# A change to a kernel

A Trainium2 kernel in raw Bass. Each change is traced through the code before it is run; then its result is given, and at the end why.

## The inputs

From the reference program:

~~~python
kernel_name = 'mk_conv_attn_hybrid_d2_conv_nchw128_r2_43427f'
~~~

The reference program's inputs, by name, type and shape:

~~~text
x: float32 [16, 64, 32, 32]
L0_conv_w_i2s: float32 [128, 64]
L0_conv_w_left: float32 [128, 32, 2]
L0_conv_b_left: float32 [128]
L0_conv_w_right: float32 [128, 32, 2]
L0_conv_b_right: float32 [128]
L0_conv_w_skip: float32 [64, 32]
L0_conv_b_skip: float32 [64]
L1_attn_W_in: float32 [64, 256]
L1_attn_W_delta: float32 [128, 128]
L1_attn_W_B: float32 [128, 128]
L1_attn_W_C: float32 [128, 128]
L1_attn_W_out: float32 [128, 64]
L1_attn_A: float32 [128, 128]
L1_attn_D: float32 [128]
L1_ffn_gate_w: float32 [32, 64]
L1_ffn_gate_b: float32 [32]
L1_ffn_weight1: float32 [32, 65, 256]
L1_ffn_weight2: float32 [32, 257, 64]
~~~

## The kernel

This version passes the check below. Parts that the changes do not touch are left out, as marked.

~~~python
from contextlib import ExitStack
import concourse.bass as bass
from concourse import mybir
F32 = mybir.dt.float32
BF16 = mybir.dt.bfloat16
ALU = mybir.AluOpType
ACT = mybir.ActivationFunctionType
AX = mybir.AxisListType
BATCH = 16
CH = 64
SIDE = 32
LEN = SIDE * SIDE
FEAT = CH // 2
STEPS = SIDE
INNER = 128
STATE = 128
EXPERTS = 32
TOPK = 8
HIDDEN = 256
# ... lines 20 to 250 stand in the diff
TERMS = 8
FOLD = 4
WIDTH = INNER // FOLD
TILES = BANK // 128
def pipelined(eng, *pieces):
    depth = max(behind for behind, _ in pieces)
    lead = (depth + 1) // 2 * 2
    def single_slot(n):
        for behind, piece in pieces:
            if 0 <= n - behind < BATCH:
                piece(n - behind, (n - behind) % 2, (n - behind) // 2)
    for n in range(lead):
        single_slot(n)
    with eng.Fori(lead // 2, BATCH // 2) as turn:
        for parity in range(2):
            for behind, piece in pieces:
                i, its_turn = (parity - behind) % 2, turn + (parity - behind) // 2
                piece(its_turn * 2 + i, i, its_turn)
    for n in range(BATCH, BATCH + depth):
# ... lines 270 to 276 stand in the diff
def scan_phase(nc, delta_dram, input_dram, readout_dram, a_t, selectors, y_dram):
    held["scan"] = dict(a_t=a_t)
def gate_phase(nc, y_dram, z_dram, x1_dram, w_out, mean_w, identity, gate_w, gate_b, x2_dram, normed_dram, logit_dram):
    def scratch(name, shape, dt=F32):
        return nc.dram_tensor(name, shape, dt, kind="Internal").ap()
    rates = scratch("rates_dram", (BATCH, INNER, TERMS, LEN), BF16)
    steps = scratch("steps_dram", (BATCH, LEN, TERMS * INNER), BF16)
    tokens = scratch("tokens_dram", (BATCH, LEN, TERMS * STATE), BF16)
# ... lines 285 to 290 stand in the diff
               decays_dram=decays, y_dram=y, **held["scan"])
    build_gate(nc, y, z_dram, x1_dram, w_out, mean_w, identity, gate_w, gate_b, x2_dram, normed_dram, logit_dram)
def build_project(nc, x1_dram, w_in, w_delta, w_b, w_c, mean_w, readout_dram, z_dram, identity,
                  rates_dram, steps_dram, tokens_dram):
    with ExitStack() as ctx:
        def sb(name, shape, dt=F32):
            return ctx.enter_context(nc.sbuf_tensor(name, shape, dt))
        sem = Semaphores(nc, ctx, "proj")
        win = sb("win", [128, CHUNKS, 2 * INNER])
        wdelta, wc, wmean = sb("wdelta", [INNER, INNER]), sb("wc", [INNER, INNER]), sb("wmean", [128, 128])
        wtok = sb("wtok", [INNER, 3, 128])
        eps = sb("eps", [128, 1])
        x = [sb(f"px{i}", [128, BANK]) for i in range(2)]
        centred, square, std = sb("centred", [128, BANK]), sb("square", [128, BANK]), sb("std", [128, BANK])
        normed = [sb(f"normed{i}", [128, BANK]) for i in range(2)]
        xs = [[sb(f"xs{i}{c}", [INNER, BANK]) for c in range(CHUNKS)] for i in range(2)]
        z = [[sb(f"z{i}{c}", [INNER, BANK]) for c in range(CHUNKS)] for i in range(2)]
        readout = [[sb(f"readout{i}{c}", [INNER, BANK]) for c in range(CHUNKS)] for i in range(2)]
        parts = [[sb(f"parts{i}{c}", [INNER, SPLITS, BANK], BF16) for c in range(CHUNKS)] for i in range(2)]
        rest = [[sb(f"rest{i}{c}", [INNER, BANK]) for c in range(CHUNKS)] for i in range(2)]
        both = [sb(f"both{i}", [128, 2, 128]) for i in range(2)]
        left = [sb(f"left{i}", [128, 2, 128]) for i in range(2)]
        steps = [sb(f"steps{c}", [128, TILES, SPLITS, INNER], BF16) for c in range(CHUNKS)]
        tokens = [sb(f"tokens{c}", [128, TILES, TERMS, STATE], BF16) for c in range(CHUNKS)]
        def ps(name):
            return ctx.enter_context(nc.psum_tensor(name, [128, BANK], F32))
# ... lines 317 to 319 left out
        weights_in, eps_set = sem("weights_in"), sem("eps_set")
        x_in = [sem(f"x_in{i}") for i in range(2)]
# ... lines 322 to 327 left out
        out_ready, part1_ready, rest1_ready, part2_ready, part3_ready = (
            sem("out_ready"), sem("part1"), sem("rest1"), sem("part2"), sem("part3"))
        readout_ready = sem("readout")
        tok_ready, both_ready, enter_ready, tok1_ready, left_ready, tok2_ready, tok3_ready = (
            sem("tok"), sem("both"), sem("enter"), sem("tok1"), sem("left"), sem("tok2"), sem("tok3"))
        STORES = 2 + SPLITS
        TOK_STORES = 1 + SPLITS
        WEIGHTS = 6 + CHUNKS
        block = ctx.enter_context(nc.Block())
        @block.sync
        def _(sp):
            for s in sem.made:
                sp.sem_inc(s, START)
            for d, s in ((wdelta, w_delta), (wc, w_c), (wmean, mean_w)):
                sp.dma_start(d[:, :], s).then_inc(weights_in, DMA)
            for k, s in enumerate((w_delta, identity, w_b)):
                sp.dma_start(wtok[:, k, :], s).then_inc(weights_in, DMA)
            for c in range(CHUNKS):
                sp.dma_start(win[:, c, :], w_in[c, :, :]).then_inc(weights_in, DMA)
            def load(b, i, turn):
                sp.wait_ge(centred_ready, START + turn * 2)
                for c in range(CHUNKS):
                    sp.dma_start(x[i][CH * c:CH * c + CH, :],
                                 x1_dram[bass.ds(b, 1), :, BANK * c:BANK * c + BANK].rearrange("b c l -> (b c) l")
                                 ).then_inc(x_in[i], DMA)
            def store(b, i, turn):
                for c in range(CHUNKS):
                    n = b * CHUNKS + c
                    sp.wait_ge(z_ready, START + n + 1)
                    sp.dma_start(z_dram[bass.ds(n, 1), :, :].rearrange("n p l -> (n p) l"), z[i][c][:, :]
                                 ).then_inc(stored[i], DMA)
                    sp.wait_ge(readout_ready, START + n + 1)
                    dst = readout_dram[bass.ds(b, 1), :, BANK * c:BANK * c + BANK]
                    sp.dma_start(dst.rearrange("b n l -> (b n) l"), readout[i][c][:, :]).then_inc(stored[i], DMA)
                    sp.wait_ge(part3_ready, START + n + 1)
                    for a in range(SPLITS):
                        dst = rates_dram[bass.ds(b, 1), :, SPLITS * a:SPLITS * a + terms_of(a), BANK * c:BANK * c + BANK]
                        sp.dma_start(dst.rearrange("b d e l -> (b d) e l"), parts[i][c][:, 0:terms_of(a), :]
                                     ).then_inc(stored[i], DMA)
                    sp.wait_ge(tok3_ready, START + (n + 1) * TILES)
                    for a in range(SPLITS):
                        dst = steps_dram[bass.ds(b, 1), BANK * c:BANK * c + BANK,
                                         SPLITS * INNER * a:SPLITS * INNER * a + terms_of(a) * INNER]
                        sp.dma_start(dst.rearrange("b (k t) e -> (b t) k e", t=128),
                                     steps[c][:, :, 0:terms_of(a), :].rearrange("p k e d -> p k (e d)")
                                     ).then_inc(tok_stored[c], DMA)
                    sp.dma_start(tokens_dram[bass.ds(b, 1), BANK * c:BANK * c + BANK, :].rearrange(
# ... lines 375 to 382 left out
        def _(pe):
            pe.wait_ge(weights_in, START + WEIGHTS * DMA)
            def mean(b, i, turn):
                pe.wait_ge(x_in[i], START + (turn + 1) * CHUNKS * DMA)
# ... lines 387 to 417 left out
        def _(act):
            act.wait_ge(eps_set, START + 1)
            def deviation(b, i, turn):
                act.wait_ge(var_ready, START + b + 1)
                act.wait_ge(normed_ready, START + b)
                act.activation(std[:, :], var_ps[:, :], ACT.Sqrt, bias=eps[:, :]).then_inc(std_ready, 1)
            def move_in(b, i, turn):
                for c in range(CHUNKS):
# ... lines 426 to 428 left out
                    act.copy(xs[i][c][:, :], xs_ps[:, :]).then_inc(xs_ready, 1)
                    act.copy(z[i][c][:, :], z_ps[:, :]).then_inc(z_ready, 1)
            def move_out(b, i, turn):
                for c in range(CHUNKS):
                    act.wait_ge(out_ready, START + b * CHUNKS + c + 1)
                    act.copy(parts[i][c][:, 0, :], delta_ps[:, :]).then_inc(part1_ready, 1)
                    act.copy(readout[i][c][:, :], c_ps[:, :]).then_inc(readout_ready, 1)
                for c in range(CHUNKS):
                    act.wait_ge(rest1_ready, START + b * CHUNKS + c + 1)
                    act.copy(parts[i][c][:, 1, :], rest[i][c][:, :]).then_inc(part2_ready, 1)
            def token_parts(c, k, a, tile, ready):
                act.copy(steps[c][:, k, a, :], tile[:, 0, :])
                act.copy(tokens[c][:, k, SPLITS * a:SPLITS * a + SPLITS, :],
                         tile[:, 1:2, :].broadcast_to([128, SPLITS, STATE])).then_inc(ready, 1)
            def move_tokens(b, i, turn):
                for m in range(CHUNKS * TILES + 1):
                    q = b * CHUNKS * TILES + m
                    if m < CHUNKS * TILES:
                        act.wait_ge(tok_ready, START + q + 1)
                        act.wait_ge(left_ready, START + q - 1)
                        act.copy(both[m % 2][:, :, :].rearrange("p k n -> p (k n)"), tok_ps[m % 2][:, 0:2 * 128]
# ... lines 450 to 459 left out
        def _(pool):
            pool.memset(eps[:, :], 1e-5).then_inc(eps_set, 1)
            def squares(b, i, turn):
                pool.wait_ge(centred_ready, START + b + 1)
                pool.wait_ge(var_ready, START + b)
                pool.tensor_tensor(square[:, :], centred[:, :], centred[:, :], ALU.mult).then_inc(square_ready, 1)
            def last_token_parts(b, i, turn):
                for m in range(CHUNKS * TILES):
                    c, k = m // TILES, m % TILES
                    pool.wait_ge(tok2_ready, START + b * CHUNKS * TILES + m + 1)
                    pool.tensor_tensor(steps[c][:, k, 2, :], left[m % 2][:, 0, :], steps[c][:, k, 1, :], ALU.subtract)
                    n = terms_of(2)
                    pool.tensor_tensor(tokens[c][:, k, TERMS - n:TERMS, :],
                                       left[m % 2][:, 1:2, :].broadcast_to([128, n, STATE]),
                                       tokens[c][:, k, SPLITS:SPLITS + n, :], ALU.subtract).then_inc(tok3_ready, 1)
            pipelined(pool, (0, squares), (2, last_token_parts))
        @block.vector
        def _(dve):
            def centre(b, i, turn):
                dve.wait_ge(mean_ready, START + b + 1)
                dve.wait_ge(normed_ready, START + b)
                dve.tensor_tensor(centred[:, :], x[i][:, :], mean_ps[:, :], ALU.subtract).then_inc(centred_ready, 1)
            def normalise(b, i, turn):
# ... lines 483 to 485 left out
                dve.tensor_tensor(normed[i][:, :], centred[:, :], std[:, :], ALU.mult).then_inc(normed_ready, 1)
            def rest_of_delta(b, i, turn):
                for c in range(CHUNKS):
                    n = b * CHUNKS + c
                    dve.wait_ge(out_ready, START + n + 1)
                    dve.wait_ge(part1_ready, START + n + 1)
                    dve.wait_ge(stored[i], START + turn * CHUNKS * STORES * DMA)
                    dve.tensor_tensor(rest[i][c][:, :], delta_ps[:, :], parts[i][c][:, 0, :],
                                      ALU.subtract).then_inc(rest1_ready, 1)
# ... lines 495 to 516 left out
HEADS = 16
GROUPS = INNER // HEADS
# ... lines 519 to 521 left out
LAST = LEN - CROWD * FULL
CPB = CROWD + 1
UPB = CPB * GROUPS
REACH = 32
# ... lines 526 to 528 left out
BLOCK = 128 // TERMS
BLOCKS = SPAN // BLOCK
QUAD = 4
# ... lines 532 to 534 left out
def build_scan(nc, readout_dram, a_t, identity, rates_dram, steps_dram, tokens_dram, decays_dram, y_dram):
    with ExitStack() as ctx:
        def sb(name, shape, dt=F32):
            return ctx.enter_context(nc.sbuf_tensor(name, shape, dt))
        sem = Semaphores(nc, ctx, "scan")
        SETS = 3
# ... lines 541 to 548 left out
        steps = [sb(f"s_steps{s}", [128, blocks[s], BLOCK, INNER], BF16) for s in range(SETS)]
# ... lines 550 to 564 left out
        rate_ps = [ctx.enter_context(nc.psum_tensor(f"rate_ps{h}", [STATE, HEADS // 2, SPAN], F32)) for h in range(2)]
        y_ps = [ctx.enter_context(nc.psum_tensor(f"y_ps{h}", [128, BANK], F32)) for h in range(2)]
        consts_in, decays_out, decays_in = sem("consts_in"), sem("decays_out"), sem("decays_in")
        pool_zeroed, vector_zeroed, y_zeroed = sem("pool_zeroed"), sem("vector_zeroed"), sem("y_zeroed")
# ... lines 569 to 579 left out
        passed = sem("passed")
        block = ctx.enter_context(nc.Block())
        LOADS = BLOCK + 1
# ... lines 583 to 591 left out
        def units_to(b, c):
            return SCAN0 + b * UPB + c * GROUPS
# ... lines 594 to 597 left out
        def following(b, u):
# ... lines 599 to 604 left out
        def _(sp):
# ... lines 606 to 617 left out
            src = decays_dram.rearrange("(g h) e n -> (h e) g n", g=GROUPS)
            for q in range(QUARTERS):
                sp.dma_start(decays[32 * q:32 * q + 32, :, q, :], src[32 * q:32 * q + 32, :, :]).then_inc(decays_in, DMA)
            def load(b, c):
# ... lines 622 to 625 left out
                src = rates_dram[bass.ds(b, 1), :, :, t0:t0 + n].rearrange("b (g h) e l -> (b h e) g l", g=GROUPS)
# ... lines 627 to 629 left out
                src = tokens_dram[bass.ds(b, 1), t0:t0 + n, :].rearrange(
                    "b (k t) (e n) -> (b t e) k n", t=BLOCK, e=TERMS)
                sp.dma_start(tokens[s][:, :, :], src).then_inc(enter_in[s], DMA)
                for t in range(BLOCK):
                    src = steps_dram[bass.ds(b, 1), t0 + t:t0 + n:BLOCK, :].rearrange(
# ... lines 635 to 638 left out
                src = readout_dram[bass.ds(b, 1), :, t0:t0 + n].rearrange("b n l -> (b n) l")
                sp.dma_start(readout[s][:, 0:n], src).then_inc(readout_in[s], DMA)
            def store_y(b, q):
                sp.wait_ge(y_moved, SCAN0 + b * SHEETS + q + 1)
                sp.sem_inc(passed, 1)
                for r in range(QUAD):
                    dst = y_dram[bass.ds(b, 1), q, r::QUAD, :].rearrange("b p d -> (b p) d")
# ... lines 646 to 667 left out
        def _(pe):
# ... lines 669 to 674 left out
            def exponents(b, c, g):
# ... lines 676 to 678 left out
                if c < CROWD:
                    for h in range(2):
                        pe.wait_ge(decay_ready, halves_to(b, c) + g * 2 + h - 1)
                        for q in range(2):
                            mm = pe.matmul(rate_ps[h][:, QUAD * q:QUAD * q + QUAD, :], decays[:, g, 2 * h + q, :],
                                           wide[s][:, g, :, :], start=True, stop=True)
                        mm.then_inc(rate_ready, 1)
                else:
                    pe.wait_ge(decay_ready, halves_to(b, c) + g - 1)
                    for q in range(QUARTERS):
                        out = rate_ps[g % 2][:, :, :].rearrange("p h l -> p (h l)")[:, QUAD * LAST * q:QUAD * LAST * (q + 1)]
                        mm = pe.matmul(out.rearrange("p (h l) -> p h l", l=LAST), decays[:, g, q, :],
                                       wide[s][:, g, :, :], start=True, stop=True)
                    mm.then_inc(rate_ready, 1)
            def enters(b, c, g, i):
# ... lines 694 to 697 left out
                if c < CROWD:
                    for k in range(BLOCKS):
                        n = min(BLOCK, FULL - BLOCK * k)
                        for h in range(2):
                            d, half = HEADS * g + HEADS // 2 * h, HEADS // 2
                            out = enter_ps[i][:, half * h:half * h + half, 1 + BLOCK * k:1 + BLOCK * k + n]
                            mm = pe.matmul(out.rearrange("p h l -> p l h"), tokens[s][0:n * TERMS, k, :],
                                           steps[s][0:n * TERMS, k, 0:n, d:d + half], start=True, stop=True)
                else:
                    out = enter_ps[i][:, :, :].rearrange("p h l -> p (h l)")[:, 0:HEADS * (LAST + 1)]
                    out = out.rearrange("p (h l) -> p h l", h=HEADS)[:, :, 1:]
                    mm = pe.matmul(out.rearrange("p h l -> p l h"), tokens[s][:, 0, :],
                                   steps[s][:, 0, :, HEADS * g:HEADS * g + HEADS], start=True, stop=True)
                mm.then_inc(enter_ready, 1)
            def contract(b, c, g):
# ... lines 713 to 720 left out
                for j in range(4):
                    k = n // 4 * j + row
                    at = REACH * k + REACH - QUAD - REACH // 2 * (c % 2) - QUAD * row
                    steps_of = room[s][:, EDGE + 1 + QUAD * k:EDGE + 1 + QUAD * k + INNER * span[s]]
                    mm = pe.matmul(y_ps[q % 2][32 * j:32 * j + REACH, :].rearrange("p (r d) -> p d r", r=QUAD),
# ... lines 726 to 869 left out
def build_gate(nc, y_dram, z_dram, x1_dram, w_out, mean_w, identity, gate_w, gate_b, x2_dram, normed_dram, logit_dram):
    TOKENS = 2 * FULL
    PIECES = ((0, 4, TOKENS), (4, 4, TOKENS), (8, 1, LAST))
    with ExitStack() as ctx:
        def sb(name, shape, dt=F32):
            return ctx.enter_context(nc.sbuf_tensor(name, shape, dt))
        def ps(name, rows=128):
            return ctx.enter_context(nc.psum_tensor(name, [rows, BANK], F32))
        sem = Semaphores(nc, ctx, "gate")
# ... lines 879 to 883 left out
        x1 = [sb(f"g_x1{i}", [128, BANK]) for i in range(2)]
# ... lines 885 to 895 left out
        weights_in, eps_set, placed = sem("weights_in"), sem("eps_set"), sem("placed")
# ... lines 897 to 905 left out
        LOADS = 2 + CHUNKS
        passed = sem("passed")
# ... lines 908 to 980 left out
            def gate_values(b, i, turn):
                act.wait_ge(loaded[i], START + (turn + 1) * LOADS * DMA)
                act.wait_ge(gated_ready, START + b * len(PIECES))
                act.activation(swish[:, :].rearrange("p (c l) -> p c l", c=CHUNKS), z[i][:, :, :], ACT.Silu
                               ).then_inc(swish_ready, 1)
# ... lines 986 to 1037 left out
def expert_phase(nc, logit_dram, normed_dram, x2_dram, identity, weight1, weight2, expert_dram, out_dram):
    TILES = LEN // 128
    ROWS1 = CH + 1
    DUOS = BATCH // 2
    with ExitStack() as ctx:
        def sb(name, shape, dt=F32):
            return ctx.enter_context(nc.sbuf_tensor(name, shape, dt))
        sem = Semaphores(nc, ctx, "expert")
# ... lines 1046 to 1067 left out
        chosen_ps = ctx.enter_context(nc.psum_tensor("chosen_ps", [128, TILES, 128], F32))
        normed_ps = ctx.enter_context(nc.psum_tensor("normed_ps", [128, TILES, CH], F32))
        pooled_ps = ctx.enter_context(nc.psum_tensor("pooled_ps", [CH, BANK], F32))
        work_ps = ctx.enter_context(nc.psum_tensor("work_ps", [128, 4, BANK], F32))
        turned_ps = [normed_ps[:, :, :], work_ps[:, 3, :].rearrange("p (t c) -> p t c", c=CH)]
        consts_in, weights_in, ones_set, spread_zeroed = (
            sem("consts_in"), sem("weights_in"), sem("ones_set"), sem("spread_zeroed"))
# ... lines 1075 to 1275 left out
    for side in ("left", "right"):
# ... lines 1277 to 1279 left out
        rows = np.zeros((128, CH), f32)
        at = FEAT if side == "left" else 0
# ... lines 1282 to 1297 left out
        np.tile(np.eye(WIDTH, dtype=f32)[:, :, None], (SPLITS, 1, STATE)),
# ... lines 1299 to 1306 left out
    x1 = scratch("x1_dram", (BATCH, CH, LEN))
# ... lines 1308 to 1324 left out
~~~

## The check

Each version is built for the chip and then run in the instruction-level simulator with its race detector on. The run must end, and the outputs must be finite and agree with the reference within bounds. A version can fail by a data race, a semaphore race, a deadlock, NaN or inf, wrong values, a read of memory that it has not written, or a refusal by the build. The simulator fills memory that was never written with NaN and refuses most reads of bytes that still belong to an earlier tile. The race detector takes semaphore waits and drains, with what follows from them, as order. Queue order serves between TensorE's matmuls and transposes, except in the row-tile case below; on another engine it does not order a compute instruction's write after an earlier compute instruction's read, whatever the distance. It also counts as data races, when nothing orders them, two engines on one PSUM bank and 32-partition quadrant, reads included; two matmuls from different row tiles of one tiling mode into one bank and quadrant; and two Pool instructions in which different Q7 cores both read or both write the same 16 partitions, the cores being counted from each operand's start partition. A wait on an engine's compute instruction covers its earlier compute instructions. Most reads of SBUF or PSUM bytes last written under another tensor's name are refused, padding included.

## Change 1, to the kernel above

~~~diff
--- before.py
+++ after.py
@@ -20,231 +20,368 @@
 BANK = 512
 DMA = 16
 START = 16
-OUT_RING = 4
+OUT_RING = 2
 GROUP = 4
 PITCH = SIDE + 1
 IMG = SIDE * PITCH
-MARGIN = 2
-RW = MARGIN + IMG + 2
 GATE_RING = 4
 STREAMS = 4
 ROUNDS = BATCH // (2 * GROUP)
 CHUNKS = LEN // BANK
 CROWS = BANK // SIDE
 CIMG = CROWS * PITCH
+X_RING = 4
+FRONT = PITCH + 3
+FIELD_PARTS = 3
 class Semaphores:
     def __init__(self, nc, ctx, phase):
         self.nc, self.ctx, self.phase, self.made = nc, ctx, phase, []
     def __call__(self, name):
         self.made.append(self.ctx.enter_context(self.nc.semaphore(f"{self.phase}_{name}")))
         return self.made[-1]
+held = {}
 def conv_phase(nc, x_pad, w_left, w_right, bias_left, bias_right, w_skip_left, w_skip_right, b_skip, x1_dram):
+    held["conv"] = dict(x_pad=x_pad, w_left=w_left, w_right=w_right, bias_left=bias_left, bias_right=bias_right,
+                        w_skip_left=w_skip_left, w_skip_right=w_skip_right, b_skip=b_skip, x1_dram=x1_dram)
+def build_conv(nc, x_pad, w_left, w_right, bias_left, bias_right, w_skip_left, w_skip_right, b_skip, x1_dram, identity):
     with ExitStack() as ctx:
         def sb(name, shape, dt=F32):
             return ctx.enter_context(nc.sbuf_tensor(name, shape, dt))
         sem = Semaphores(nc, ctx, "conv")
-        rows = [sb(f"rows{s}", [128, GROUP, RW]) for s in range(STREAMS)]
+        IMAGES = 2 * GROUP
+        rows = sb("rows", [128, GROUP, FRONT + IMG + 2])
         feat = [sb(f"feat{s}", [128, IMG]) for s in range(STREAMS)]
         cell = [sb(f"cell{s}", [128, LEN]) for s in range(STREAMS)]
         gates = [sb(f"gates{i}", [128, 4, BANK]) for i in range(GATE_RING)]
-        forgot = [sb(f"forgot{c}", [128, BANK]) for c in range(CHUNKS)]
-        entered = [sb(f"entered{c}", [128, BANK]) for c in range(CHUNKS)]
-        squashed = [sb(f"squashed{c}", [128, BANK]) for c in range(CHUNKS)]
-        weights = [sb("weights_left", [128, 128]), sb("weights_right", [128, 128])]
-        biases = [sb("biases_left", [128, 4]), sb("biases_right", [128, 4])]
-        skip_w = [sb("skip_w_left", [128, CH]), sb("skip_w_right", [128, CH])]
+        squashed = [sb(f"squashed{i}", [128, BANK]) for i in range(2)]
+        fields = sb("fields", [128, IMAGES, 4, LEN], BF16)
+        parts = [sb(f"field_parts{i}", [128, FIELD_PARTS, LEN], BF16) for i in range(2)]
+        x = [sb(f"x_{i}", [128, IMG]) for i in range(X_RING)]
+        x1 = [sb(f"x1_{i}", [128, BANK]) for i in range(OUT_RING)]
+        weights, x_weights = sb("weights", [128, 2, 128]), sb("x_weights", [128, 128])
+        field_w = [sb("field_w_left", [128, 4, FEAT], BF16), sb("field_w_right", [128, 4, FEAT], BF16)]
+        eye = sb("eye", [FIELD_PARTS * FEAT, FEAT])
+        bias, bias_rest = sb("bias", [1, 2, FEAT, 4]), sb("bias_rest", [1, 2, 4, FEAT])
+        bias_parts = sb("bias_parts", [1, FIELD_PARTS, 2, 4, FEAT], BF16)
+        skip_w = [sb(f"skip_w{s}", [128, CH]) for s in range(STREAMS)]
         skip_b = sb("skip_b", [128, 1])
-        x1 = [sb(f"x1_{i}", [128, BANK]) for i in range(OUT_RING)]
-        pre = [ctx.enter_context(nc.psum_tensor(f"pre{c}", [128, 4, BANK], F32)) for c in range(CHUNKS)]
-        weights_in, zeroed, state_zeroed = sem("weights_in"), sem("zeroed"), sem("state_zeroed")
-        x_in = [sem(f"x_in{s}") for s in range(STREAMS)]
+        pre = [[ctx.enter_context(nc.psum_tensor(f"pre{side}{j}", [128, 2, BANK], F32)) for j in range(2)]
+               for side in range(2)]
+        banks = [pre[i % 2][i // 2] for i in range(4)]
+        weights_in, bias_in, bias_step = sem("weights_in"), sem("bias_in"), sem("bias_step")
+        pool_zeroed, vector_zeroed = sem("pool_zeroed"), sem("vector_zeroed")
+        x_in = [sem(f"x_in{i}") for i in range(X_RING)]
+        fields_summed, part1_ready, rest_ready, part2_ready, part3_ready = (
+            sem("fields_summed"), sem("part1_ready"), sem("rest_ready"), sem("part2_ready"), sem("part3_ready"))
+        fields_in = [sem(f"fields_in{i}") for i in range(2)]
         pre_ready, gates_ready, forgot_ready, entered_ready = (
             sem("pre_ready"), sem("gates_ready"), sem("forgot_ready"), sem("entered_ready"))
         cell_ready, squashed_ready, feat_ready = sem("cell_ready"), sem("squashed_ready"), sem("feat_ready")
-        rows_in = [sem(f"rows_in{s}") for s in range(STREAMS)]
+        rows_in = [sem(f"rows_in{h}") for h in range(2)]
         skip_ready, x1_ready = sem("skip_ready"), sem("x1_ready")
         x1_out = [sem(f"x1_out{i}") for i in range(OUT_RING)]
         passed = sem("passed")
         block = ctx.enter_context(nc.Block())
-        def side(s):
-            return s // 2
-        def half(s):
-            return s % 2
-        SLOTS = STREAMS * CHUNKS
-        SKIPS = 2 * GROUP * CHUNKS
+        UNITS = 2 * CHUNKS
+        SKIPS = IMAGES * CHUNKS
+        LOADS = 2 * IMAGES // X_RING
+        PAIR = ((2, 3), (0, 1))
+        SHIFT = ((PITCH + 1, 1), (PITCH - 1, -1))
+        MOVES = 2 * GROUP
+        WEIGHTS = 2 * STREAMS + 2 + STREAMS + FIELD_PARTS
+        FIELD_MOVES = 4 * FIELD_PARTS
         def image(tile, at):
             return tile[..., at:at + CIMG].rearrange("p (h w) -> p h w", w=PITCH)[:, :, 0:SIDE]
-        above = [(PITCH + 1, IMG - PITCH - 1), (PITCH - 1, IMG - PITCH + 1)]
-        same = [(1, IMG), (-1, IMG)]
-        MOVES = 2 * GROUP
+        def flat(tile):
+            return tile.rearrange("p c l -> p (c l)")
+        def stream(side, h):
+            return 2 * side + h
+        def ring(p, side):
+            return p % 2 * 2 + side
+        def units_to(r, t, p):
+            return (r * STEPS + t) * UNITS + p
         @block.sync
         def _(sp):
             for s in sem.made:
                 sp.sem_inc(s, START)
-            for d, s in ((weights[0], w_left), (weights[1], w_right), (biases[0], bias_left),
-                         (biases[1], bias_right), (skip_w[0], w_skip_left), (skip_w[1], w_skip_right)):
-                sp.dma_start(d[:, :], s).then_inc(weights_in, DMA)
+            for side, b in ((0, bias_left), (1, bias_right)):
+                sp.dma_start(bias[:, side, :, :], b[0:FEAT, :].rearrange("(o c) g -> o c g", o=1)).then_inc(bias_in, DMA)
+            for side, w in ((0, w_left), (1, w_right)):
+                for h in range(2):
+                    at = FEAT * stream(side, h)
+                    for part in range(2):
+                        sp.dma_start(weights[at:at + FEAT, part, :], w[FEAT * part:FEAT * part + FEAT, :]
+                                     ).then_inc(weights_in, DMA)
+            sp.dma_start(x_weights[CH:128, :], w_left[CH:128, :]).then_inc(weights_in, DMA)
             sp.dma_start(skip_b[CH:128, :], b_skip).then_inc(weights_in, DMA)
-            sp.wait_ge(zeroed, START + 2)
+            sp.wait_ge(vector_zeroed, START + 1)
+            for side, w in ((0, w_skip_left[FEAT:CH, :]), (1, w_skip_right[0:FEAT, :])):
+                for h in range(2):
+                    at = FEAT * stream(side, h)
+                    sp.dma_start(skip_w[stream(side, h)][at:at + FEAT, :], w).then_inc(weights_in, DMA)
+            for p in range(FIELD_PARTS):
+                sp.dma_start(eye[FEAT * p:FEAT * p + FEAT, :], identity[0:FEAT, 0:FEAT]).then_inc(weights_in, DMA)
+            def load_x(r, n):
+                i = n % IMAGES
+                src = x_pad[bass.ds(r * IMAGES + i, 1), :, :].rearrange("q c p -> (q c) p")
+                sp.dma_start(x[n % X_RING][CH:128, :], src).then_inc(x_in[n % X_RING], DMA)
+            def set_bias_rows():
+                sp.wait_ge(bias_step, START + 4)
+                for side in range(2):
+                    for p in range(FIELD_PARTS):
+                        at = FIELD_PARTS * FEAT + p
+                        sp.dma_start(field_w[side][at:at + 1, :, :], bias_parts[:, p, side, :, :]).then_inc(weights_in, DMA)
             with sp.Fori(0, ROUNDS) as r:
-                for s in (0, 2, 1, 3):
-                    sp.wait_ge(x1_ready, START + r * SKIPS - (1 - half(s)) * SKIPS // 2)
-                    src = x_pad[bass.ds((r * 2 + half(s)) * GROUP, GROUP), :, :].rearrange("q c p -> c q p")
-                    sp.dma_start(rows[s][CH:128, :, MARGIN:MARGIN + IMG], src).then_inc(x_in[s], DMA)
+                sp.wait_ge(x1_ready, START + r * SKIPS)
+                sp.sem_inc(passed, 1)
+                for n in range(X_RING):
+                    load_x(r, n)
+                for i in range(IMAGES):
+                    sp.wait_ge(part3_ready, START + r * IMAGES + i + 1)
+                    sp.sem_inc(passed, 1)
+                    for g in range(2):
+                        for p in range(FIELD_PARTS):
+                            sp.dma_start(fields[FEAT * p:FEAT * p + FEAT, i, g, :],
+                                         parts[i % 2][FEAT * g:FEAT * g + FEAT, p, :]).then_inc(fields_in[i % 2], DMA)
+                    load_x(r, i + X_RING)
+                    if i == 0:
+                        set_bias_rows()
                 with sp.Fori(0, STEPS) as t:
-                    for s in range(STREAMS):
-                        sp.wait_ge(feat_ready, START + (r * STEPS + t) * SLOTS + CHUNKS * (s + 1))
-                        for q in range(GROUP):
-                            for part, (to, n) in ((0, above[side(s)]), (1, same[side(s)])):
-                                sp.dma_start(rows[s][32 * part:32 * part + 32, q, MARGIN + to:MARGIN + to + n],
-                                             feat[s][32 * q:32 * q + 32, 0:n]).then_inc(rows_in[s], DMA)
+                    for h in range(2):
+                        for side in range(2):
+                            s = stream(side, h)
+                            sp.wait_ge(feat_ready, START + 2 * units_to(r, t, CHUNKS * h + CHUNKS - 1) + side + 1)
+                            for q in range(GROUP):
+                                sp.dma_start(rows[FEAT * s:FEAT * s + FEAT, q, FRONT:FRONT + IMG],
+                                             feat[s][FEAT * q:FEAT * q + FEAT, :]).then_inc(rows_in[h], DMA)
                 for k in range(SKIPS):
-                    h, q, c = k // (GROUP * CHUNKS), k // CHUNKS % GROUP, k % CHUNKS
+                    i, c = k // CHUNKS, k % CHUNKS
                     sp.wait_ge(x1_ready, START + r * SKIPS + k + 1)
-                    dst = x1_dram[bass.ds((r * 2 + h) * GROUP + q, 1), :, BANK * c:BANK * c + BANK]
+                    dst = x1_dram[bass.ds(r * IMAGES + i, 1), :, BANK * c:BANK * c + BANK]
                     sp.dma_start(dst.rearrange("b c l -> (b c) l"), x1[k % OUT_RING][CH:128, :]
                                  ).then_inc(x1_out[k % OUT_RING], DMA)
+                    if c == CHUNKS - 1 and i + X_RING < IMAGES:
+                        load_x(r, IMAGES + i + X_RING)
             for i in range(OUT_RING):
                 sp.wait_ge(x1_out[i], START + ROUNDS * SKIPS // OUT_RING * DMA)
         @block.tensor
         def _(pe):
-            pe.wait_ge(weights_in, START + 7 * DMA)
+            pe.wait_ge(weights_in, START + WEIGHTS * DMA)
             with pe.Fori(0, ROUNDS) as r:
-                pe.wait_ge(state_zeroed, START + (r + 1) * 2)
+                pe.wait_ge(x1_ready, START + r * SKIPS)
+                pe.sem_inc(passed, 1)
+                for i in range(IMAGES):
+                    pe.wait_ge(x_in[i % X_RING], START + (r * LOADS + i // X_RING + 1) * DMA)
+                    pe.wait_ge(rest_ready, START + r * IMAGES + i - 3)
+                    for c in range(CHUNKS):
+                        mm = pe.matmul(banks[i % 4][:, c, :], x_weights[CH:128, :], image(x[i % X_RING][CH:128, :], CIMG * c),
+                                       start=True, stop=True)
+                    mm.then_inc(fields_summed, 1)
+                pe.wait_ge(weights_in, START + (WEIGHTS + 2 * FIELD_PARTS) * DMA)
+                pe.wait_ge(vector_zeroed, START + 2)
+                pe.wait_ge(pool_zeroed, START + r + 2)
+                pe.wait_ge(rest_ready, START + (r + 1) * IMAGES)
                 pe.sem_inc(passed, 1)
                 with pe.Fori(0, STEPS) as t:
-                    for s in range(STREAMS):
-                        pe.wait_ge(rows_in[s], START + (r * STEPS + t) * MOVES * DMA)
-                        pe.wait_ge(x_in[s], START + (r + 1) * DMA)
-                        for c in range(CHUNKS):
-                            k = s * CHUNKS + c
-                            pe.wait_ge(gates_ready, START + (r * STEPS + t) * SLOTS + k - CHUNKS + 1)
-                            for g in range(4):
-                                for q in range(GROUP):
-                                    mm = pe.matmul(pre[c][32 * q:32 * q + 32, g, :],
-                                                   weights[side(s)][:, 32 * g:32 * g + 32],
-                                                   image(rows[s][:, q, :], MARGIN + CIMG * c),
-                                                   start=True, stop=True)
-                            mm.then_inc(pre_ready, 1)
-                pe.wait_ge(gates_ready, START + (r + 1) * STEPS * SLOTS)
+                    for p in range(UNITS):
+                        h, c = p // CHUNKS, p % CHUNKS
+                        for j in range(2):
+                            pe.wait_ge(gates_ready, START + 4 * units_to(r, t, p) - 2 + 2 * j)
+                            if c == 0 and j == 0:
+                                for i in range(2):
+                                    pe.wait_ge(fields_in[i], START + (r * 4 + 2 * h + 2) * FIELD_MOVES * DMA)
+                            for side in range(2):
+                                for k, g in enumerate(PAIR[j]):
+                                    for q in range(GROUP):
+                                        pe.matmul(pre[side][j][FEAT * q:FEAT * q + FEAT, k, :], field_w[side][:, g, :],
+                                                  fields[:, GROUP * h + q, g, BANK * c:BANK * c + BANK],
+                                                  start=True, stop=False)
+                            if j == 0:
+                                pe.wait_ge(rows_in[h], START + (r * STEPS + t) * MOVES * DMA)
+                                pe.sem_inc(passed, 1)
+                            for k, g in enumerate(PAIR[j]):
+                                for part in range(2):
+                                    for q in range(GROUP):
+                                        for side in range(2):
+                                            at = FEAT * stream(side, h)
+                                            mm = pe.matmul(pre[side][j][FEAT * q:FEAT * q + FEAT, k, :],
+                                                           weights[at:at + FEAT, part, FEAT * g:FEAT * g + FEAT],
+                                                           image(rows[at:at + FEAT, q, :], FRONT + CIMG * c - SHIFT[side][part]),
+                                                           start=False, stop=part == 1)
+                                            if k == 1 and part == 1 and q == GROUP - 1:
+                                                mm.then_inc(pre_ready, 1)
+                pe.wait_ge(gates_ready, START + 4 * units_to(r + 1, 0, 0))
                 for k in range(SKIPS):
                     h, q, c = k // (GROUP * CHUNKS), k // CHUNKS % GROUP, k % CHUNKS
-                    if q == 0 and c == 0:
-                        for s in (h, 2 + h):
-                            pe.wait_ge(rows_in[s], START + (r + 1) * STEPS * MOVES * DMA)
+                    if k == 0:
+                        for moved in rows_in:
+                            pe.wait_ge(moved, START + (r + 1) * STEPS * MOVES * DMA)
                     if k >= 4:
                         pe.wait_ge(x1_ready, START + r * SKIPS + k - 3)
-                    out = pre[k // 2 % 2][CH:128, k % 2, :]
-                    pe.matmul(out, skip_w[0][:, :], image(rows[h][:, q, :], MARGIN + 1 + CIMG * c),
+                    out = banks[k % 4][CH:128, 0, :]
+                    pe.matmul(out, skip_w[stream(0, h)][:, :], image(rows[:, q, :], FRONT + CIMG * c),
                               start=True, stop=False)
-                    pe.matmul(out, skip_w[1][:, :], image(rows[2 + h][:, q, :], MARGIN - 1 + CIMG * c),
+                    pe.matmul(out, skip_w[stream(1, h)][:, :], image(rows[:, q, :], FRONT + CIMG * c - PITCH),
                               start=False, stop=True).then_inc(skip_ready, 1)
-        def slot(r, t, k):
-            return START + (r * STEPS + t) * SLOTS + k + 1
-        def steps(eng, r, first, body):
+        def unit_loop(eng, first, body):
             first(0)
             with eng.Fori(0, STEPS - 1) as t:
-                for k in range(SLOTS):
-                    body(t, k, True)
-            for k in range(SLOTS):
-                body(STEPS - 1, k, k + 1 < SLOTS)
+                for p in range(UNITS):
+                    body(t, p, True)
+            for p in range(UNITS):
+                body(STEPS - 1, p, p + 1 < UNITS)
+        def after(t, p):
+            return t + (p + 1) // UNITS, (p + 1) % UNITS
         @block.scalar
         def _(act):
-            act.wait_ge(weights_in, START + 7 * DMA)
-            def gate_values(r, t, k):
-                act.wait_ge(pre_ready, slot(r, t, k))
-                act.wait_ge(feat_ready, slot(r, t, k - GATE_RING))
-                for g in range(4):
-                    a = act.activation(gates[k % GATE_RING][:, g, :], pre[k % CHUNKS][:, g, :], ACT.Sigmoid,
-                                       bias=biases[side(k // CHUNKS)][:, g:g + 1])
-                a.then_inc(gates_ready, 1)
-            def squash(r, t, k):
-                c, s = k % CHUNKS, k // CHUNKS
-                act.wait_ge(cell_ready, slot(r, t, k))
-                act.activation(squashed[c][:, :], cell[s][:, BANK * c:BANK * c + BANK],
+            def gate_values(r, t, p, side, j):
+                n = units_to(r, t, p)
+                act.wait_ge(pre_ready, START + 4 * n + 2 * j + side + 1)
+                if j == 0:
+                    act.wait_ge(feat_ready, START + 2 * n - 4 + side + 1)
+                first = PAIR[j][0]
+                act.activation(gates[ring(p, side)][:, first:first + 2, :], pre[side][j][:, :, :], ACT.Sigmoid
+                               ).then_inc(gates_ready, 1)
+            def squash(r, t, p, side):
+                h, c = p // CHUNKS, p % CHUNKS
+                act.wait_ge(cell_ready, START + 2 * units_to(r, t, p) + side + 1)
+                act.activation(squashed[side][:, :], cell[stream(side, h)][:, BANK * c:BANK * c + BANK],
                                ACT.Tanh).then_inc(squashed_ready, 1)
             with act.Fori(0, ROUNDS) as r:
-                def body(t, k, following):
-                    if following:
-                        gate_values(r, t + (k + 1) // SLOTS, (k + 1) % SLOTS)
-                    squash(r, t, k)
-                steps(act, r, lambda t: gate_values(r, t, 0), body)
+                def part1(i):
+                    act.wait_ge(fields_summed, START + r * IMAGES + i + 1)
+                    act.wait_ge(fields_in[i % 2], START + (r * 4 + i // 2) * FIELD_MOVES * DMA)
+                    act.copy(parts[i % 2][:, 0, :], flat(banks[i % 4])).then_inc(part1_ready, 1)
+                def part2(i):
+                    act.wait_ge(rest_ready, START + r * IMAGES + i + 1)
+                    act.copy(parts[i % 2][:, 1, :], flat(gates[i % 2][:, 0:2, :])).then_inc(part2_ready, 1)
+                def move(i):
+                    act.wait_ge(part3_ready, START + r * IMAGES + i + 1)
+                    act.sem_inc(passed, 1)
+                    for g in range(2, 4):
+                        for p in range(FIELD_PARTS):
+                            act.dma_start(fields[FEAT * p:FEAT * p + FEAT, i, g, :],
+                                          parts[i % 2][FEAT * g:FEAT * g + FEAT, p, :]).then_inc(fields_in[i % 2], DMA)
+                part1(0)
+                for i in range(IMAGES):
+                    if i + 1 < IMAGES:
+                        part1(i + 1)
+                    part2(i)
+                    move(i)
+                def first(t):
+                    for side in range(2):
+                        gate_values(r, t, 0, side, 0)
+                def body(t, p, following):
+                    for side in range(2):
+                        gate_values(r, t, p, side, 1)
+                    for side in range(2):
+                        squash(r, t, p, side)
+                        if following:
+                            gate_values(r, *after(t, p), side, 0)
+                unit_loop(act, first, body)
         @block.gpsimd
         def _(pool):
-            for s in range(2):
-                pool.memset(rows[s][:, :, :], 0.0)
-                z = pool.memset(feat[s][:, :], 0.0)
-            z.then_inc(zeroed, 1)
-            pool.wait_ge(zeroed, START + 2)
+            pool.memset(fields[FIELD_PARTS * FEAT:128, :, :, :], 1.0).then_inc(pool_zeroed, 1)
+            pool.wait_ge(pool_zeroed, START + 1)
             with pool.Fori(0, ROUNDS) as r:
-                pool.wait_ge(x1_ready, START + r * SKIPS - SKIPS // 2)
-                pool.sem_inc(passed, 1)
-                for s in (0, 2):
-                    pool.memset(rows[s][0:CH, :, :], 0.0)
                 pool.wait_ge(x1_ready, START + r * SKIPS)
                 pool.sem_inc(passed, 1)
-                pool.memset(rows[1][0:CH, :, :], 0.0).then_inc(state_zeroed, 1)
-                with pool.Fori(0, STEPS) as t:
-                    for k in range(SLOTS):
-                        c = k % CHUNKS
-                        pool.wait_ge(gates_ready, slot(r, t, k))
-                        pool.wait_ge(cell_ready, slot(r, t, k - CHUNKS))
-                        pool.tensor_tensor(entered[c][:, :], gates[k % GATE_RING][:, 2, :],
-                                           gates[k % GATE_RING][:, 3, :], ALU.mult).then_inc(entered_ready, 1)
+                pool.memset(rows[:, :, :], 0.0)
+                for s in range(STREAMS):
+                    z = pool.memset(cell[s][:, :], 0.0)
+                z.then_inc(pool_zeroed, 1)
         @block.vector
         def _(dve):
-            for s in range(2, STREAMS):
-                dve.memset(rows[s][:, :, :], 0.0)
-                z = dve.memset(feat[s][:, :], 0.0)
-            z.then_inc(zeroed, 1)
-            dve.wait_ge(zeroed, START + 2)
-            dve.wait_ge(weights_in, START + 7 * DMA)
+            for side in range(2):
+                dve.memset(field_w[side][FIELD_PARTS * FEAT:128, :, :], 0.0)
+            for s in range(STREAMS):
+                w = dve.memset(skip_w[s][:, :], 0.0)
+            w.then_inc(vector_zeroed, 1)
+            dve.wait_ge(bias_in, START + 2 * DMA)
+            by_gate = bias[:, :, :, :].rearrange("o s c g -> o s g c")
+            dve.tensor_copy(bias_parts[:, 0, :, :, :], by_gate).then_inc(bias_step, 1)
+            dve.wait_ge(bias_step, START + 1)
+            dve.tensor_tensor(bias_rest[:, :, :, :], by_gate, bias_parts[:, 0, :, :, :], ALU.subtract
+                              ).then_inc(bias_step, 1)
+            dve.wait_ge(bias_step, START + 2)
+            dve.tensor_copy(bias_parts[:, 1, :, :, :], bias_rest[:, :, :, :]).then_inc(bias_step, 1)
+            dve.wait_ge(bias_step, START + 3)
+            dve.tensor_tensor(bias_parts[:, 2, :, :, :], bias_rest[:, :, :, :], bias_parts[:, 1, :, :, :], ALU.subtract
+                              ).then_inc(bias_step, 1)
+            for s in range(STREAMS):
+                dve.memset(feat[s][:, :], 0.0)
+            dve.wait_ge(weights_in, START + WEIGHTS * DMA)
+            for side in range(2):
+                for g in range(4):
+                    w = dve.tensor_copy(field_w[side][0:FIELD_PARTS * FEAT, g, :], eye[:, :])
+            w.then_inc(vector_zeroed, 1)
+            dve.wait_ge(vector_zeroed, START + 2)
             with dve.Fori(0, ROUNDS) as r:
-                dve.wait_ge(x1_ready, START + r * SKIPS)
+                def rest(i):
+                    dve.wait_ge(part1_ready, START + r * IMAGES + i + 1)
+                    dve.tensor_tensor(flat(gates[i % 2][:, 0:2, :]), flat(banks[i % 4]), parts[i % 2][:, 0, :], ALU.subtract
+                                      ).then_inc(rest_ready, 1)
+                def part3(i):
+                    dve.wait_ge(part2_ready, START + r * IMAGES + i + 1)
+                    dve.tensor_tensor(parts[i % 2][:, 2, :], flat(gates[i % 2][:, 0:2, :]), parts[i % 2][:, 1, :],
+                                      ALU.subtract).then_inc(part3_ready, 1)
+                rest(0)
+                for i in range(IMAGES):
+                    if i + 1 < IMAGES:
+                        rest(i + 1)
+                    part3(i)
+                dve.wait_ge(pool_zeroed, START + r + 2)
                 dve.sem_inc(passed, 1)
-                for s in range(STREAMS):
-                    dve.memset(cell[s][:, :], 0.0)
-                dve.memset(rows[3][0:CH, :, :], 0.0).then_inc(state_zeroed, 1)
-                dve.wait_ge(state_zeroed, START + (r + 1) * 2)
-                dve.sem_inc(passed, 1)
-                def forget(t, k):
-                    c, s = k % CHUNKS, k // CHUNKS
-                    dve.wait_ge(gates_ready, slot(r, t, k))
-                    dve.tensor_tensor(forgot[c][:, :], gates[k % GATE_RING][:, 1, :],
-                                      cell[s][:, BANK * c:BANK * c + BANK], ALU.mult).then_inc(forgot_ready, 1)
-                def enter(t, k):
-                    c, s = k % CHUNKS, k // CHUNKS
-                    dve.wait_ge(entered_ready, slot(r, t, k))
-                    dve.wait_ge(forgot_ready, slot(r, t, k))
-                    dve.tensor_tensor(cell[s][:, BANK * c:BANK * c + BANK], forgot[c][:, :], entered[c][:, :],
-                                      ALU.add).then_inc(cell_ready, 1)
-                def new_features(t, k):
-                    c, s = k % CHUNKS, k // CHUNKS
-                    dve.wait_ge(squashed_ready, slot(r, t, k))
-                    dve.wait_ge(rows_in[s], START + (r * STEPS + t) * MOVES * DMA)
-                    dve.tensor_tensor(image(feat[s][:, :], CIMG * c), gates[k % GATE_RING][:, 0, :].rearrange(
-                        "p (h w) -> p h w", w=SIDE), squashed[c][:, :].rearrange("p (h w) -> p h w", w=SIDE),
+                def enter(t, p, side):
+                    dve.wait_ge(gates_ready, START + 4 * units_to(r, t, p) + side + 1)
+                    g = gates[ring(p, side)]
+                    dve.tensor_tensor(g[:, 2, :], g[:, 2, :], g[:, 3, :], ALU.mult).then_inc(entered_ready, 1)
+                def forget(t, p, side):
+                    h, c = p // CHUNKS, p % CHUNKS
+                    dve.wait_ge(gates_ready, START + 4 * units_to(r, t, p) + 2 + side + 1)
+                    g = gates[ring(p, side)]
+                    dve.tensor_tensor(g[:, 1, :], g[:, 1, :], cell[stream(side, h)][:, BANK * c:BANK * c + BANK], ALU.mult
+                                      ).then_inc(forgot_ready, 1)
+                def add(t, p, side):
+                    h, c = p // CHUNKS, p % CHUNKS
+                    n = units_to(r, t, p)
+                    dve.wait_ge(entered_ready, START + 2 * n + side + 1)
+                    dve.wait_ge(forgot_ready, START + 2 * n + side + 1)
+                    g = gates[ring(p, side)]
+                    dve.tensor_tensor(cell[stream(side, h)][:, BANK * c:BANK * c + BANK], g[:, 1, :], g[:, 2, :], ALU.add
+                                      ).then_inc(cell_ready, 1)
+                def new_features(t, p, side):
+                    h, c = p // CHUNKS, p % CHUNKS
+                    s = stream(side, h)
+                    dve.wait_ge(squashed_ready, START + 2 * units_to(r, t, p) + side + 1)
+                    dve.wait_ge(rows_in[h], START + (r * STEPS + t) * MOVES * DMA)
+                    dve.tensor_tensor(image(feat[s][:, :], CIMG * c), gates[ring(p, side)][:, 0, :].rearrange(
+                        "p (h w) -> p h w", w=SIDE), squashed[side][:, :].rearrange("p (h w) -> p h w", w=SIDE),
                         ALU.mult).then_inc(feat_ready, 1)
                 def first(t):
-                    forget(t, 0)
-                    enter(t, 0)
-                def body(t, k, following):
-                    after = t + (k + 1) // SLOTS, (k + 1) % SLOTS
-                    if following:
-                        forget(*after)
-                    new_features(t, k)
-                    if following:
-                        enter(*after)
-                steps(dve, r, first, body)
+                    for side in range(2):
+                        enter(t, 0, side)
+                def body(t, p, following):
+                    for side in range(2):
+                        forget(t, p, side)
+                    for side in range(2):
+                        add(t, p, side)
+                    for side in range(2):
+                        new_features(t, p, side)
+                        if following:
+                            enter(*after(t, p), side)
+                unit_loop(dve, first, body)
                 for k in range(SKIPS):
-                    h, q, c = k // (GROUP * CHUNKS), k // CHUNKS % GROUP, k % CHUNKS
+                    i, c = k // CHUNKS, k % CHUNKS
+                    if c == 0:
+                        dve.wait_ge(x_in[i % X_RING], START + (r * LOADS + 2 + i // X_RING + 1) * DMA)
                     dve.wait_ge(skip_ready, START + r * SKIPS + k + 1)
                     dve.wait_ge(x1_out[k % OUT_RING], START + (r * (SKIPS // OUT_RING) + k // OUT_RING) * DMA)
                     dve.scalar_tensor_tensor(
                         out=x1[k % OUT_RING][CH:128, :].rearrange("p (h w) -> p h w", w=SIDE),
-                        in0=pre[k // 2 % 2][CH:128, k % 2, :].rearrange("p (h w) -> p h w", w=SIDE),
+                        in0=banks[k % 4][CH:128, 0, :].rearrange("p (h w) -> p h w", w=SIDE),
                         scalar=skip_b[CH:128, :],
-                        in1=image(rows[h][CH:128, q, :], MARGIN + CIMG * c),
+                        in1=image(x[i % X_RING][CH:128, :], CIMG * c),
                         op0=ALU.add, op1=ALU.add).then_inc(x1_ready, 1)
 SPLITS = 3
 PAIRS = BATCH * CHUNKS
@@ -270,7 +407,6 @@
         single_slot(n)
 def terms_of(a):
     return SPLITS if a < SPLITS - 1 else SPLITS - 1
-held = {}
 def project_phase(nc, x1_dram, w_in, w_delta, w_b, w_c, mean_w, delta_dram, input_dram, readout_dram, z_dram):
     held["project"] = dict(x1_dram=x1_dram, w_in=w_in, w_delta=w_delta, w_b=w_b, w_c=w_c, mean_w=mean_w,
                            z_dram=z_dram)
@@ -285,6 +421,7 @@
     decays = scratch("decays_dram", (INNER, TERMS, STATE), BF16)
     readout = scratch("readouts_dram", (BATCH, STATE, LEN))
     y = scratch("y_rows_dram", (BATCH, SHEETS, 128, INNER))
+    build_conv(nc, identity=identity, **held["conv"])
     build_project(nc, identity=identity, readout_dram=readout, rates_dram=rates, steps_dram=steps, tokens_dram=tokens,
                   **held["project"])
     build_scan(nc, identity=identity, readout_dram=readout, rates_dram=rates, steps_dram=steps, tokens_dram=tokens,
~~~

### Trace

1. The hunks, in order.
- Constants: `OUT_RING` 4 to 2, `MARGIN`/`RW` gone, `X_RING = 4`, `FRONT = 36`, `FIELD_PARTS = 3`. `held` moves up.
- `conv_phase` stores arguments; `build_conv` builds with `identity`.
- Tiles: one `rows`; new `fields`, `parts`, `x`, `field_w`, `eye`, `bias*`; `forgot`/`entered` gone. PSUM `pre[side][j]`, alias `banks`. New semaphores.
- Sync: constant loads, `load_x`, `set_bias_rows`, field moves, eight row moves per half and step, stores.
- PE: x products, then bf16 field matmuls plus K=32 row matmuls, then skips.
- ACT, Pool, DVE: splits into bf16 parts, new gate order, in-place products.
- Last hunk: `build_conv` called before `build_project`.

2. Space, per partition: rows 17504, feat 16896, cell 16384, gates 32768, squashed 4096, fields 65536, parts 12288, x 16896, x1 4096, small ones about 6.8 KB. That is about 193 KB of about 212,800 bytes. PSUM: four tiles of 4 KiB, exactly eight banks. Both fit.

3. Constant counts. `weights_in`: 8 weights, 1 x_weights, 1 skip_b, 4 skip_w, 3 eye = 17. `WEIGHTS = 2 * STREAMS + 2 + STREAMS + FIELD_PARTS` = 17. Bias rows add 6 = `2 * FIELD_PARTS`. Can a bias-row increment meet the wait for 17? In round 0 they follow `sp.wait_ge(bias_step, START + 4)` and `part3_ready` 17, which needs PE and DVE past their wait for 17. This closes.

4. Zeroing. `skip_w` and `field_w` rows 96 to 127 are cleared before `vector_zeroed` 17, which SP awaits. The second increment needs weights whose DMAs follow that wait, so it cannot meet it. `fields` rows 96 to 127 hold 1.0 from Pool, covered for PE by `pool_zeroed` 18. Bias rows sit at partitions 96, 97, 98, and the remaining weight rows are zero.

5. x ring. Loads n = 0..3, then 4..11 in the image loop, then 12..15 in the skip loop: 16 over 4 slots, 4 each = `LOADS`. PE image 5 waits for count 2 on slot 1; DVE skip image 5 waits for 2 + 1 + 1 = 4. Reload n = 12 follows `x1_ready` for k = 1, the last read of image 0. This closes.

6. Field splitting. Does `rest(i + 1)` overwrite `gates` still being read by `part3(i - 1)`? It waits on `part1(i + 1)`, which ACT issues after `move(i - 1)` waited on `part3_ready`. Closed. PE reuse of `banks[i % 4]` waits for `rest_ready` at i - 3. `part1(2)` waits `fields_in[0]` at 12 * 16: six SP and six ACT DMAs for image 0, which is `FIELD_MOVES`. PE's wait for 2 * 12 * 16 comes after `rest_ready` 24, so images 0 to 5 have landed. Each image's moves follow completion of the previous one of that parity.

7. Recurrence. Unit n makes gate counts 4n+1..4n+4, j=0 first. PE waits 4n-2 for j=0 and 4n for j=1, so the previous unit has been evacuated. Unit 5 waits 18 and 20 above START. Each `start=True` clears one bank and quadrant, and the `k` index gives each gate its own bank. When h changes, row tiles change from 0/64 to 32/96 on the same banks and quadrants; the gate waits order those. ACT ring reuse waits for feature count 2n - 4 + side + 1, which is unit n-2. `add` waits its `forgot_ready`; the earlier `squash` read was awaited by `new_features`.

8. Rows. `rows_in[h]` gets 2 * 4 = 8 moves per step = `MOVES`. The DMA for side 0 follows features that follow side 0's last matmul read. Indices: left above 36 - 34 = 2; right same ends at 36 + 528 + 1 + 528 = 1093 of 1094. Skip reads: left feat[pos], right feat[pos - 33], as the removed code's shifts gave. Using `w_left[CH:128, :]` for both sides needs equal x rows in `w_right`; the host lines deciding that are left out.

9. Skips: 16 per round on two slots gives 8 per slot; the final wait is 2 * 16 // 2 = 16 DMAs per slot. Pool's next memset of `rows` and `cell` waits `x1_ready` START + 16, after all skips. Closed.

10. Where does `set_bias_rows()` run? `if i == 0:` is Python's image index, and the whole loop stands inside `with sp.Fori(0, ROUNDS) as r`. ROUNDS = 2, so the six DMAs run in both rounds. In round 1 SP waits `part3_ready` START + 9, then `bias_step` START + 4, already met, and again writes `field_w[side][at:at + 1, :, :]`, partitions 96 to 98.

11. What orders PE's round 1 reads of `field_w[side][:, g, :]` after those writes? The PE line is `pe.wait_ge(weights_in, START + (WEIGHTS + 2 * FIELD_PARTS) * DMA)`, 16 + 23 * 16 = 384 in either round, with no r. Round 0 already brought it to 384, so round 1 passes at once, while the second six would raise it to 480.

12. Could another wait cover them? `vector_zeroed`, `pool_zeroed` and `rest_ready` concern DVE and Pool. `fields_in` counts later DMAs, some from the same SP queue. The Trainium skill's DMA page says completion is not FIFO per issuing engine and that only the DMA's own completion semaphore gives order. `x_in` counts other DMAs likewise. No printed wait anywhere asks for `weights_in` above 384.

13. Does the write at least follow round 0's reads? Yes: `part3_ready` START + 9 descends from PE's round 1 products. The unordered pair is the round 1 DMA write against the round 1 field matmul read. The bytes rewritten are identical, so values would not change, but the detector goes by order.

14. Builder risk: `flat(banks[i % 4])` rearranges a tensor handle rather than a slice; the language of the kernel shows a tensor rearranged directly, so this stays a small doubt.

15. Weighing. The counts in the ring, gate and skip protocols agree. The fault met first is the repeated bias-row DMA in round 1, unordered with PE reads on every schedule. The smaller doubts are the handle rearrange (build) and the shared x weights (values). The forecast is a data race on `field_w`.

Verdict before the run: it fails with a data race (chance of passing: 12 in 100).

### Result

The version passed the check. It also gave the right result on a Trainium2 chip.

## Why change 1 passed

A near version failed with a data race:

~~~text
RaceCondition: Serialization hazard (Pool instruction with Q7 core 6 writing SBUF partitions 96-111 then Pool instruction with Q7 core 0 writing SBUF partitions 96-111): the earlier instruction is Pool instruction #8 and engine Pool is only synchronized with Pool instructions through #4 when the current instruction issues; two Q7 cores both reading, or both writing, the same 16 SBUF partitions at the same time can corrupt data and hang the Pool engine (seen on trn2 hardware). Make the Pool engine wait for the earlier instruction's completion before it issues the current one.
Earlier instruction:
I-1625 :  PL Memset out=[dt.float32@feat3_set:[[1056, 128], [1, 1056]]] mode=Const constant=0 
[cut]
~~~

From that version to this one (the hunks that bear on the fault; 5 others are left out):

~~~diff
--- before.py
+++ after.py
@@ -287,6 +282,4 @@
         @block.gpsimd
         def _(pool):
-            for s in range(STREAMS):
-                pool.memset(feat[s][:, :], 0.0)
             pool.memset(fields[FIELD_PARTS * FEAT:128, :, :, :], 1.0).then_inc(pool_zeroed, 1)
             pool.wait_ge(pool_zeroed, START + 1)
@@ -316,4 +309,6 @@
             dve.tensor_tensor(bias_parts[:, 2, :, :, :], bias_rest[:, :, :, :], bias_parts[:, 1, :, :, :], ALU.subtract
                               ).then_inc(bias_step, 1)
+            for s in range(STREAMS):
+                dve.memset(feat[s][:, :], 0.0)
             dve.wait_ge(weights_in, START + WEIGHTS * DMA)
             for side in range(2):
~~~

The near version broke at Pool's start. `pool.memset(fields[FIELD_PARTS * FEAT:128, :, :, :], 1.0)` starts at partition 96, so Q7 core 0 writes partitions 96-111. A memset starting at partition 0 has core 6 write them.

The near version issued four `feat` memsets on Pool just before it, with no wait. Its message names that pair: core 6 in the `feat3` memset, then core 0 on partitions 96-111. The second instruction is cut, but core 0 has those partitions only when the operand starts at 96, as the `fields` memset's does. This version has DVE clear `feat`, so that pair is gone. The next Pool memset, `rows[:, :, :]`, would form the reverse pair, but `pool.wait_ge(pool_zeroed, START + 1)` orders it. The rule on cores comes from the check and the message.

The repeated bias rows are ordered too. The six DMAs follow image 0's moves on SP. PE in round 1 waits for `fields_in` at `START + (r * 4 + 2 * h + 2) * FIELD_MOVES * DMA`. For h = 0 that is all moves of images 0 to 3, and SP's six moves for each of images 1 to 3 were issued later on SP.

The trace in hindsight. Step 12 went wrong: "`fields_in` counts later DMAs, some from the same SP queue", then dismissed. It cut short the Trainium skill's DMA page. There, each engine's increment is a strongly ordered write that lands after every earlier write of that engine. The later `fields` moves have 32 partitions on both sides, so k = 16 and all engines report, the ones carrying bias rows included. The page's warning concerns a later DMA on fewer engines. Steps 11 and 13 are right that `weights_in` gives no order and that the bytes are identical, but the pair is not unordered. Step 15's "on every schedule" falls with it.

Step 4 looked at Pool's 1.0 rows without asking which cores write them. Step 9 visited the `rows` memset only for its `x1_ready` wait in the next round, and no step visited the `pool_zeroed` wait between it and the `fields` memset. The doubts of steps 8 (shared x weights) and 14 (`flat` on a handle) are no faults in the passing version.

To carry over. When a DMA's own semaphore wait is stale in a later loop round, follow waits on later DMAs of the same issuing engine, and count their engines, before calling it unordered. When Pool memsets start at different partitions, count the cores from each start and look for a wait between them.
